# A change to a kernel

A Trainium2 kernel in Tile for eight cores. Each change is traced through the code before it is run; then its result is given, and at the end why.

## The inputs

From the reference program:

~~~python
kernel_name = 'mk_conv_preact_d1_conv_nhwc64_5c4015'
_drawn_inputs = setup_float32
def setup_float32(seed: int = 0):
    np.random.seed(seed)
    _w = jnp.asarray
    def _rec_inputs():
        import jax
        import jax.numpy as jnp
        _gk = jax.random.key(0)
        x = -0.0004039 + 1 * jax.random.normal(jax.random.fold_in(_gk, 1), (1, 512, 384, 64), jnp.float32)
        return x
    x = _rec_inputs()
    def _L0_conv_setup():
        import jax, jax.numpy as jnp
        import numpy as np
        INF = 1000000000.0
        EPS = 1e-05
        def layer_norm(x, g, b):
            mu = jnp.mean(x, axis=-1, keepdims=True)
            var = jnp.mean(jnp.square(x - mu), axis=-1, keepdims=True)
            return (x - mu) * jax.lax.rsqrt(var + EPS) * g + b
        key = jax.random.key(0)
        ks = jax.random.split(key, 12)
        B, S, N = (1, 512, 384)
        c_in, c_hid, c_z, H = (64, 32, 128, 8)
        d = c_hid * H
        sc = lambda fan: 1.0 / np.sqrt(fan)
        return {'m': jax.random.normal(ks[0], (B, S, N, c_in), jnp.float32), 'z': jax.random.normal(ks[1], (B, N, N, c_z), jnp.float32), 'mask': jnp.ones((B, N, N), jnp.float32), 'gamma_m': jnp.ones((c_in,), jnp.float32), 'beta_m': jnp.zeros((c_in,), jnp.float32), 'gamma_z': jnp.ones((c_z,), jnp.float32), 'beta_z': jnp.zeros((c_z,), jnp.float32), 'w_z': jax.random.normal(ks[2], (c_z, H), jnp.float32) * sc(c_z), 'b_z': jnp.zeros((H,), jnp.float32), 'w_v': jax.random.normal(ks[3], (c_in, d), jnp.float32) * sc(c_in), 'b_v': jnp.zeros((d,), jnp.float32), 'w_g': jax.random.normal(ks[4], (c_in, d), jnp.float32) * sc(c_in), 'b_g': jnp.zeros((d,), jnp.float32), 'w_o': jax.random.normal(ks[5], (d, c_in), jnp.float32) * sc(d), 'b_o': jnp.zeros((c_in,), jnp.float32)}
    _L0_conv_all = _L0_conv_setup()
    _L0_conv_in = {k: v for k, v in _L0_conv_all.items() if k in ('z', 'mask', 'gamma_m', 'beta_m', 'gamma_z', 'beta_z', 'w_z', 'b_z', 'w_v', 'b_v', 'w_g', 'b_g', 'w_o', 'b_o', )}
    del _L0_conv_all
    return {
        "x": x,
        "L0_conv_z": _L0_conv_in["z"],
        "L0_conv_mask": _L0_conv_in["mask"],
        "L0_conv_gamma_m": _L0_conv_in["gamma_m"],
        "L0_conv_beta_m": _L0_conv_in["beta_m"],
        "L0_conv_gamma_z": _L0_conv_in["gamma_z"],
        "L0_conv_beta_z": _L0_conv_in["beta_z"],
        "L0_conv_w_z": _L0_conv_in["w_z"],
        "L0_conv_b_z": _L0_conv_in["b_z"],
        "L0_conv_w_v": _L0_conv_in["w_v"],
        "L0_conv_b_v": _L0_conv_in["b_v"],
        "L0_conv_w_g": _L0_conv_in["w_g"],
        "L0_conv_b_g": _L0_conv_in["b_g"],
        "L0_conv_w_o": _L0_conv_in["w_o"],
        "L0_conv_b_o": _L0_conv_in["b_o"],
    }
def setup_float32(seed=0):
    import zlib
    import numpy as np
    out = dict(_drawn_inputs(seed))
    spreads = {'L0_conv_gamma_m': (1.0, 0.6),
     'L0_conv_beta_m': (0.0, 0.1),
     'L0_conv_gamma_z': (1.0, 0.6),
     'L0_conv_beta_z': (0.0, 2.0),
     'L0_conv_b_z': (0.0, 2.0),
     'L0_conv_b_v': (0.0, 0.1),
     'L0_conv_b_g': (0.0, 2.0),
     'L0_conv_b_o': (0.0, 0.1)}
    factors = {}
    for name, (base, spread) in spreads.items():
        noise = np.random.default_rng([zlib.crc32(name.encode()), seed]).standard_normal(out[name].shape)
        drawn = base * np.exp(spread * noise) if base else spread * noise
        out[name] = jnp.asarray(drawn.astype(out[name].dtype))
    for name, factor in factors.items():
        out[name] = (out[name] * factor).astype(out[name].dtype)
    return out
def setup_inputs():
    return {k: jnp.asarray(v).astype(jnp.bfloat16) for k, v in setup_float32(0).items()}
~~~

## The kernel

This version passes the check below. Lines that stand in the diff are not repeated here, as marked.

~~~python
from contextlib import ExitStack
import ml_dtypes
import numpy as np
from concourse import mybir
from concourse.libnrt import ArmIdentity
from concourse.replica_groups import get_dma_mask_from_physical
BF = mybir.dt.bfloat16
F32 = mybir.dt.float32
ET = mybir.EngineType
AF = mybir.ActivationFunctionType
OP = mybir.AluOpType
AX = mybir.AxisListType
S = 64
# ... lines 14 to 22 stand in the diff
    return {
        "x": (None, c, None, None),
        "L0_conv_z": (None, c, None, None),
        "L0_conv_mask": (None, c, None),
    }
def _arm_of_logical():
    return {a.logical: a for a in (ArmIdentity(k, n=128) for k in range(128))}
def kernel(tc, ins, outs):
    nc = tc.nc
    out = outs[0]
    x = ins["x"]
    z = ins["L0_conv_z"]
    mask = ins["L0_conv_mask"]
    arms = _arm_of_logical()
    P64 = np.eye(64) - 1.0 / 64
    P128 = np.eye(128) - 1.0 / 128
    idx = np.arange(128)
    grp = ((idx[:, None] % 64) // 2 == (idx[None, :] % 64) // 2) / 32.0
    pbd = np.kron(np.eye(2), P64)
    pdup = np.concatenate([np.concatenate([P64, P64], 1)] * 2, 0)
    cf = np.concatenate([P128, grp, pbd, pdup], 1).astype(np.float32)
    hot = np.zeros((128, 2, 32))
    for par in range(2):
        for uh in range(2):
            hot[64 * uh:64 * uh + 64, par, 2 * par + uh] = 1.0 / 64
    onesz = np.zeros((128, 4, 32))
    for s_ in range(4):
        onesz[:, s_, 8 * s_:8 * s_ + 8] = 1.0 / 128
    spread = np.zeros((128, 2, 2, 128))
    for hf in range(2):
        for mi2 in range(2):
            for uh in range(2):
                for par in range(2):
                    spread[64 * hf + 32 * mi2 + 2 * par + uh, mi2, uh, 64 * par:64 * par + 64] = 1.0
    sel = np.zeros((128, 3, 4, 4, 8))
    for g_ in range(3):
        for sub in range(4):
            for t_ in range(4):
                sel[16 * g_ + 4 * sub + t_, g_, t_, sub, :] = 1.0
    cb = np.concatenate([a.reshape(128, -1) for a in (hot, onesz, spread, sel)], 1).astype(ml_dtypes.bfloat16)
    cf_t = nc.inline_tensor(cf, name="tab_f32")
    cb_t = nc.inline_tensor(cb, name="tab_bf16")
    with ExitStack() as st:
        cp = st.enter_context(tc.sbuf_pool(name="consts", bufs=1))
# ... lines 67 to 76 stand in the diff
            return vp.tile([128, 3072], BF, tag="v", name=name)
        def col(name):
            return ins["L0_conv_" + name][:].rearrange("(p o) -> p o", o=1)
        nc.scalar.preload_act_table_set("natural_log_exp_and_others")
        identt = cp.tile([128, 128], BF, name="ident")
        nc.gpsimd.memset(identt[:], 0.0)
        nc.gpsimd.affine_select(out=identt[:], in_=identt[:], compare_op=OP.not_equal, fill=1.0, base=0,
                                pattern=[[-1, 128]], channel_multiplier=1)
        ident = identt[:]
        XC = 8
        xa = []
        for i in range(S // XC):
            t = big.tile([96, XC * 256], BF, tag=f"xa{i}", name="xa")
            nc.sync.dma_start(out=t[:].rearrange("p (s f) -> p s f", s=XC),
                              in_=x[0, i * XC:(i + 1) * XC].rearrange("s (p j) c -> p s (j c)", j=4))
            xa.append(t[:].rearrange("p (s j c) -> p s j c", s=XC, j=4))
        vecs = cp.tile([128, 9], BF, name="vecs")
        wz = cp.tile([128, 8], BF, name="wz")
        wvg = cp.tile([64, 512], BF, name="wvg")
        wo = cp.tile([128, 2, 64], BF, name="wo")
        bo = cp.tile([128, 64], BF, name="bo")
        mk = cp.tile([48, N], BF, name="mk")
        cfs = cp.tile([128, 512], F32, name="cfs")
        cbs = cp.tile([128, cb.shape[1]], BF, name="cbs")
        nc.sync.dma_start(out=wz[:], in_=ins["L0_conv_w_z"][:, :])
        nc.sync.dma_start(out=cfs[:], in_=cf_t[:, :])
        nc.sync.dma_start(out=cbs[:], in_=cb_t[:, :])
        nc.sync.dma_start(out=wvg[:, 0:256], in_=ins["L0_conv_w_v"][:, :])
        nc.sync.dma_start(out=wvg[:, 256:512], in_=ins["L0_conv_w_g"][:, :])
        nc.gpsimd.dma_start(out=vecs[:, 2:3], in_=col("gamma_z"))
        nc.gpsimd.dma_start(out=vecs[0:64, 0:1], in_=col("gamma_m"))
        nc.gpsimd.dma_start(out=vecs[0:64, 1:2], in_=col("beta_m"))
        nc.gpsimd.dma_start(out=vecs[:, 3:4], in_=col("beta_z"))
        nc.gpsimd.dma_start(out=vecs[:, 8:9], in_=ins["L0_conv_b_z"][:].rearrange("(o h e) -> o h e", o=1, e=1).to_broadcast([16, 8, 1]))
        nc.gpsimd.dma_start(out=vecs[:, 4:6], in_=ins["L0_conv_b_v"][:].rearrange("(g p) -> p g", g=2))
        nc.gpsimd.dma_start(out=vecs[:, 6:8], in_=ins["L0_conv_b_g"][:].rearrange("(g p) -> p g", g=2))
        p128 = cfs[:, 0:128]
        grpm = cfs[:, 128:256]
        pbdm = cfs[:, 256:384]
        pdupm = cfs[:, 384:512]
        hots = cbs[:, 0:64].rearrange("p (s m) -> p s m", s=2)
        onesz_s = cbs[:, 64:192].rearrange("p (s m) -> p s m", s=4)
# ... lines 119 to 140 stand in the diff
            for uu in range(4):
                for j in range(4):
                    for par in range(2):
                        o_ = (uu % 2) * 384 + j * 96
                        nc.tensor.transpose(pt[64 * par:64 * par + 64, uu // 2, o_:o_ + 96], xa[u4][:, 2 * uu + par, j, :], ident[0:96, 0:96])
            u0 = u4 * 4
            nc.scalar.copy(out=xT[:, u0:u0 + 2, :].rearrange("p u (n j) -> p u j n", j=4),
# ... lines 148 to 289 stand in the diff
                xc = bank2("xc")
                for uh in range(2):
                    for par in range(2):
                        nc.tensor.matmul(xc[64 * uh:64 * uh + 64, par, 0:N], w1[64 * par:64 * par + 64, :],
                                         xT[64 * par:64 * par + 64, 2 * m + uh, :], start=True, stop=True)
# ... lines 295 to 308 stand in the diff
            bc = bank2("bc")
            for uh in range(2):
# ... lines 311 to 354 stand in the diff
            s0 = sum(CHUNKS[:ch])
            for arm in tc.SwitchCoreId([ET.Pool, ET.SP], n=128):
                r = arm.logical % 8
                root = arms[arm.logical - r]
                if r != 0:
                    cc.remote_dma(stag[ch][r].rearrange("s p f -> p s f"), ost[:],
                                  remote_sem=cc.sems[2 + ch], pid=root.pa.pnc, routing_id=root.pa.rid,
                                  dma_engine_mask=get_dma_mask_from_physical(arm.pa.phys, root.pa.phys))
                else:
                    cc.wait_entry_barrier(synchronizes=[stag[ch][:]])
                    n = sum(get_dma_mask_from_physical(arms[arm.logical + k].pa.phys, arm.pa.phys).bit_count() for k in range(1, 8))
                    nc.sync.dma_start(out=out[0, s0:s0 + sc].rearrange("s (p j) c -> p s (j c)", p=128), in_=ost[:])
                    cc.wait_inc(cc.sems[2 + ch], n, acquire=[stag[ch][:]])
                    for k in range(1, 8):
# ... lines 369 to 411 stand in the diff
                    for hg in range(2):
                        nc.tensor.matmul(po[:, par * 192 + j * 64:par * 192 + j * 64 + 64],
                                         og[:, hg, par, :].rearrange("p (n j) -> p j n", j=3)[:, j, :],
# ... lines 415 to 426 stand in the diff
~~~

## The check

Each version is built for the chip and then run in the instruction-level simulator with its race detector on. The run must end, and the outputs must be finite and agree with the reference within bounds. A version can fail by a data race, a semaphore race, a deadlock, NaN or inf, wrong values, a read of memory that it has not written, or a refusal by the build. The simulator fills memory that was never written with NaN and refuses most reads of bytes that still belong to an earlier tile. Tile gives a tile its slot at its first write; tiles of one tag take their slots in the order in which the code first writes them, while other ready work may be reordered; a deadlock over slots is found when the kernel is built. The race detector takes semaphore waits and drains, with what follows from them, as order. Queue order serves between TensorE's matmuls and transposes, except in the row-tile case below; on another engine it does not order a compute instruction's write after an earlier compute instruction's read, whatever the distance. It also counts as data races, when nothing orders them, two engines on one PSUM bank and 32-partition quadrant, reads included; two matmuls from different row tiles of one tiling mode into one bank and quadrant; and two Pool instructions in which different Q7 cores both read or both write the same 16 partitions, the cores being counted from each operand's start partition. A wait on an engine's compute instruction covers its earlier compute instructions. Most reads of SBUF or PSUM bytes last written under another tensor's name are refused, padding included.

## Change 1, to the kernel above

~~~diff
--- before.py
+++ after.py
@@ -14,9 +14,9 @@
 N = 384
 NQ = 48
 H = 8
-CHUNKS = [8] * 7 + [4, 4]
-VBUFS = 9
-LOOKAHEAD = 8
+CHUNKS = [8] * 7 + [4, 2, 2]
+VBUFS = 7
+LOOKAHEAD = 4
 NOSYNC = mybir.DependencyInfo(mybir.DependencyClass.NoSync, mybir.DependencyReason.DATA)
 def input_shard_spec():
     c = ("core_a", "core_b", "hbm")
@@ -67,10 +67,14 @@
         big = st.enter_context(tc.sbuf_pool(name="big", bufs=1))
         vp = st.enter_context(tc.sbuf_pool(name="vp", bufs=VBUFS))
         lp = st.enter_context(tc.sbuf_pool(name="lp", bufs=2))
-        psA = st.enter_context(tc.psum_pool(name="psA", bufs=4))
         psB = st.enter_context(tc.psum_pool(name="psB", bufs=2))
+        ps0 = ExitStack()
+        psC = ps0.enter_context(tc.psum_pool(name="psC", bufs=3))
+        psM = ps0.enter_context(tc.psum_pool(name="psM", bufs=1))
         def bank(name, dt=F32, w=512):
-            return psA.tile([128, w], dt, tag="a1", name=name)
+            return psM.tile([128, w], dt, tag="m1", name=name)
+        def accbank(name):
+            return psC.tile([128, 512], F32, tag="acc", name=name)
         def bank2(name, dt=F32, w=512):
             return psB.tile([128, 2, w], dt, tag="b2", name=name)
         def vtile(name):
@@ -119,22 +123,24 @@
         spreads = cbs[:, 192:704].rearrange("p (a u m) -> p a u m", a=2, u=2)
         sels = cbs[:, 704:1088].rearrange("p (g m) -> p g m", g=3)
         stats_all = cp.tile([128, 8, 2], F32, name="stats_all")
-        w_all = big.tile([128, 8, 3, H, NQ], BF, name="w_all")
+        w_all = big.tile([128, 3, 8, 3, H, 16], BF, name="w_all")
         stag = [nc.dram_tensor(f"stag{i}", [8, sc, 128, 192], BF, kind="Internal") for i, sc in enumerate(CHUNKS)]
         cc = st.enter_context(tc.collective(
             replica_groups=[list(range(8))],
-            shared_outs=[stats_all[:], w_all[:]] + [t[:] for t in stag],
-            sems=2 + len(CHUNKS)))
+            shared_outs=[stats_all[:]] + [w_all[:, g_] for g_ in range(3)] + [t[:] for t in stag],
+            sems=4 + len(CHUNKS)))
         zts = [vtile("zt") for _ in range(6)]
         def zload(c8):
             nc.sync.dma_start(out=zts[c8][:].rearrange("p (q f) -> p q f", q=8),
                               in_=z[0, c8 * 8:c8 * 8 + 8].rearrange("q (p j) c -> p q (j c)", j=3))
-        for c8 in range(3):
+        nc.sync.dma_start(out=mk[:], in_=mask[0])
+        for c8 in range(6):
             zload(c8)
-        nc.sync.dma_start(out=mk[:], in_=mask[0])
+        st.enter_context(tc.manual_schedule(engines={ET.PE, ET.Activation, ET.DVE}))
         xT = big.tile([128, 32, N], BF, name="xT")
-        bst = cp.tile([128, 24, 6], F32, name="bst")
-        acc = cp.tile([128, 2, 8], F32, name="acc")
+        bst = cp.tile([128, 28, 6], F32, name="bst")
+        acc = cp.tile([128, 2, 4], F32, name="acc")
+        nbn = 0
         junk = cp.tile([128, N], BF, name="junk")
         for u4 in range(8):
             pt = bank2("xt", BF, 1024)
@@ -148,142 +154,97 @@
                            in_=pt[:, 0, 0:768].rearrange("p (u j n) -> p u j n", u=2, j=4))
             nc.scalar.copy(out=xT[:, u0 + 2, :].rearrange("p (n j) -> p j n", j=4),
                            in_=pt[:, 1, 0:384].rearrange("p (j n) -> p j n", j=4))
-            nc.scalar.activation(out=xT[:, u0 + 3, :].rearrange("p (n j) -> p j n", j=4),
-                                 in_=pt[:, 1, 384:768].rearrange("p (j n) -> p j n", j=4), func=AF.Copy, accum_out=acc[:, 0, u4:u4 + 1])
-            nc.scalar.activation(out=junk[:], in_=pt[:, 1, 384:768], func=AF.Square, accum_out=acc[:, 1, u4:u4 + 1])
-            for uu in range(3):
-                lastbn = nc.vector.bn_stats(out=bst[:, u4 * 3 + uu, :], in_=xT[:, u0 + uu, :])
+            dst = xT[:, u0 + 3, :].rearrange("p (n j) -> p j n", j=4)
+            src = pt[:, 1, 384:768].rearrange("p (j n) -> p j n", j=4)
+            if u4 % 2:
+                nc.scalar.activation(out=dst, in_=src, func=AF.Copy, accum_out=acc[:, 0, u4 // 2:u4 // 2 + 1])
+                nc.scalar.activation(out=junk[:], in_=pt[:, 1, 384:768], func=AF.Square, accum_out=acc[:, 1, u4 // 2:u4 // 2 + 1])
+            else:
+                nc.scalar.copy(out=dst, in_=src)
+            for uu in range(4 - u4 % 2):
+                nc.vector.bn_stats(out=bst[:, nbn, :], in_=xT[:, u0 + uu, :])
+                nbn += 1
         mv = cp.tile([128, 4], F32, name="mv")
         nc.vector.bn_aggr(out=mv[:, 0:2], in_=bst[:].rearrange("p a b -> p (a b)"))
         nc.vector.scalar_tensor_tensor(out=mv[:, 1:2], in0=mv[:, 0:1], scalar=mv[:, 0:1], in1=mv[:, 1:2], op0=OP.mult, op1=OP.add)
         nc.vector.tensor_reduce(out=mv[:, 2:4], in_=acc[:], axis=AX.X, op=OP.add)
         nc.vector.tensor_scalar(out=mv[:, 2:4], in0=mv[:, 2:4], scalar1=1.0 / (32 * N), scalar2=None, op0=OP.mult)
         mine = cp.tile([128, 2], F32, name="mine")
-        imine = nc.vector.scalar_tensor_tensor(out=mine[:], in0=mv[:, 0:2], scalar=0.75, in1=mv[:, 2:4], op0=OP.mult, op1=OP.add)
+        nc.vector.scalar_tensor_tensor(out=mine[:], in0=mv[:, 0:2], scalar=28.0 / 32, in1=mv[:, 2:4], op0=OP.mult, op1=OP.add)
         i1 = cc.remote_dma_broadcast_einops(stats_all[:], mine[:], remote_sem=cc.sems[0], repeat="R p f -> S p R f")
         cc.wait_inc(cc.sems[0], i1, acquire=[stats_all[:]])
-        for c8 in range(3, 6):
-            nc.gpsimd.tensor_copy(out=zts[c8][0:1, 0:1], in_=mine[0:1, 0:1])
-            zload(c8)
         nc.gpsimd.dma_start(out=wo[:], in_=ins["L0_conv_w_o"][:, :].rearrange("(g p) c -> p g c", g=2))
         nc.gpsimd.dma_start(out=bo[:], in_=ins["L0_conv_b_o"][:].rearrange("(o c) -> o c", o=1).to_broadcast([128, 64]))
-        setup = ExitStack()
-        setup.enter_context(tc.issue_after(imine.ins))
         eps = cp.tile([128, 1], F32, name="eps")
         nc.vector.memset(eps[:], 1e-5)
         vf = cp.tile([128, 9], F32, name="vf")
         gwz = cp.tile([128, 8], F32, name="gwz")
         nc.vector.tensor_copy(out=vf[:, 2:3], in_=vecs[:, 2:3])
         nc.vector.tensor_scalar(out=gwz[:], in0=wz[:], scalar1=vf[:, 2:3], scalar2=None, op0=OP.mult)
-        pwz = bank2("pwz")[:, 0, :]
+        pwz = bank("pwz")
         nc.tensor.matmul(pwz[:, 0:8], p128, gwz[:], start=True, stop=True)
         wzp = cp.tile([128, 4, 32], BF, name="wzp")
         nc.gpsimd.memset(wzp[:], 0.0)
         for s_ in range(4):
             nc.vector.tensor_copy(out=wzp[:, s_, 8 * s_:8 * s_ + 8], in_=pwz[:, 0:8])
-        lnexp = []
-        mt = cp.tile([128, 3, N], F32, name="mt")
-        wmine = cp.tile([128, 3, H, NQ], BF, name="wmine")
-        zst = ExitStack()
-        zp = zst.enter_context(tc.sbuf_pool(name="zp", bufs=2))
-        zs = zst.enter_context(tc.sbuf_pool(name="zs", bufs=1))
-        lgs = []
-        def zgroup(g_):
-            pl, pm, pe = bank("pl"), bank("pm"), bank("pe")
-            for c4 in range(4):
-                zt = zts[2 * g_ + c4 // 2][:].rearrange("p (q j c) -> p q j c", q=8, j=3)
-                pz = bank2("pz", BF, 1024)
-                for q_ in range(4):
-                    for j in range(3):
-                        o_ = (q_ % 2) * 384 + j * 128
-                        nc.tensor.transpose(pz[:, q_ // 2, o_:o_ + 128], zt[:, (c4 % 2) * 4 + q_, j, :], ident)
-                zT = zp.tile([128, 4, N], BF, name="zT")
-                sq = zp.tile([128, 4, N], BF, name="sqz")
-                nc.vector.tensor_copy(out=zT[:].rearrange("p (a b) n -> p a (b n)", a=2), in_=pz[:, :, 0:768])
-                if c4 == 1:
-                    nc.gpsimd.tensor_tensor(out=sq[:], in0=zT[:], in1=zT[:], op=OP.mult)
-                else:
-                    nc.scalar.activation(out=sq[:], in_=zT[:], func=AF.Square)
-                for (pp, lhs, rhs) in ((pl, wzp, zT), (pm, onesz_s, zT), (pe, onesz_s, sq)):
-                    for t_ in range(4):
-                        nc.tensor.matmul(pp[32 * t_:32 * t_ + 32, 0:N], lhs[:, c4, :], rhs[:, t_, :], start=(c4 == 0), stop=(c4 == 3))
-            m2 = zs.tile([128, N], F32, name="m2")
-            nc.scalar.activation(out=m2[:], in_=pm[:, 0:N], func=AF.Square)
-            va = zs.tile([128, N], F32, name="va")
-            nc.vector.tensor_tensor(out=va[:], in0=pe[:, 0:N], in1=m2[:], op=OP.subtract)
-            sdz = zs.tile([128, N], F32, name="sdz")
-            nc.scalar.activation(out=sdz[:], in_=va[:], func=AF.Ln, bias=eps[:])
-            rz = zs.tile([128, N], F32, name="rz")
-            nc.scalar.activation(out=rz[:], in_=sdz[:], func=AF.Exp, scale=-0.5)
-            lg = zs.tile([128, N], F32, name="lg")
-            lg2 = zs.tile([128, N], F32, tag=f"lg2{g_}", name="lg2")
-            nmx = zs.tile([128, 1], F32, tag=f"nmx{g_}", name="nmx")
-            nc.vector.tensor_tensor(out=lg[:], in0=pl[:, 0:N], in1=rz[:], op=OP.mult)
-            nc.vector.scalar_tensor_tensor(out=lg2[:], in0=lg[:], scalar=bz[:], in1=mt[:, g_, :], op0=OP.add, op1=OP.add)
-            nc.vector.tensor_reduce(out=nmx[:], in_=lg2[:], axis=AX.X, op=OP.max, negate=True)
-            ex = zs.tile([128, N], F32, name="ex")
-            sm = zs.tile([128, 1], F32, name="sm")
-            lnexp.append(nc.scalar.activation(out=ex[:], in_=lg2[:], func=AF.Exp, bias=nmx[:], accum_out=sm[:]))
-            rs = zs.tile([128, 1], F32, name="rs")
-            nc.vector.reciprocal(out=rs[:], in_=sm[:])
-            wn = zs.tile([128, N], BF, name="wn")
-            nc.vector.tensor_scalar(out=wn[:].rearrange("p (n j) -> p j n", j=3), in0=ex[:].rearrange("p (j n) -> p j n", j=3), scalar1=rs[:], scalar2=None, op0=OP.mult)
-            pw = bank2("pw", BF, 1024)[:, 0, :]
-            for kt in range(3):
-                nc.tensor.transpose(pw[:, kt * 128:kt * 128 + 128], wn[:, kt * 128:kt * 128 + 128], ident)
-            for kt in range(3):
-                nc.vector.tensor_copy(
-                    out=wmine[:, kt, :, g_ * 16:g_ * 16 + 16].rearrange("p h (s t) -> p t s h", t=4),
-                    in_=pw[:, kt * 128:kt * 128 + 128].rearrange("p (t s h) -> p t s h", t=4, s=4))
         wzr = cp.tile([128, 16, 8], BF, name="wzr")
         nc.gpsimd.tensor_copy(out=wzr[:], in_=wz[:].rearrange("p (o h) -> p o h", o=1).to_broadcast([128, 16, 8]))
-        pbz = bank2("pbz")[:, 0, :]
+        pbz = bank("pbz")
         nc.tensor.matmul(pbz[:, 0:1], wzr[:].rearrange("p t h -> p (t h)"), vecs[:, 3:4], start=True, stop=True)
         bz = cp.tile([128, 1], F32, name="bz")
         nc.vector.tensor_tensor(out=bz[:], in0=pbz[:, 0:1], in1=vecs[:, 8:9], op=OP.add)
-        for g_ in range(3):
-            pmk = bank2("pmk")[:, 0, :]
-            nc.tensor.matmul(pmk[:, 0:N], sels[0:48, g_, :], mk[:].rearrange("p (n j) -> p j n", j=3), start=True, stop=True)
-            nc.vector.tensor_scalar(out=mt[:, g_, :], in0=pmk[:, 0:N], scalar1=-1.0, scalar2=1e9, op0=OP.add, op1=OP.mult)
-        zgroup(0)
+        mt = cp.tile([128, 3, N], F32, name="mt")
         gwm = cp.tile([64, 512], F32, name="gwm")
-        nc.vector.tensor_copy(out=vf[0:64, 0:1], in_=vecs[0:64, 0:1])
-        nc.vector.tensor_scalar(out=gwm[:], in0=wvg[:], scalar1=vf[0:64, 0:1], scalar2=None, op0=OP.mult)
-        pwc = bank2("pwc")[:, 0, :]
-        nc.tensor.matmul(pwc[:, :], pdupm[0:64, :], gwm[:], start=True, stop=True)
         wc = cp.tile([128, 512], F32, name="wc")
-        nc.vector.tensor_copy(out=wc[:], in_=pwc[:])
-        pb0 = bank2("pb0")[:, 0, :]
-        for b_ in range(4):
-            nc.tensor.matmul(pb0[:, b_:b_ + 1], wvg[:, 128 * b_:128 * b_ + 128], vecs[0:64, 1:2], start=True, stop=True)
         b0 = cp.tile([128, 4], F32, name="b0")
-        nc.vector.tensor_tensor(out=b0[:], in0=pb0[:, 0:4], in1=vecs[:, 4:8], op=OP.add)
-        setup.close()
+        def setup2():
+            for g_ in range(3):
+                pmk = bank("pmk")
+                nc.tensor.matmul(pmk[:, 0:N], sels[0:48, g_, :], mk[:].rearrange("p (n j) -> p j n", j=3), start=True, stop=True)
+                nc.vector.tensor_scalar(out=mt[:, g_, :], in0=pmk[:, 0:N], scalar1=-1.0, scalar2=1e9, op0=OP.add, op1=OP.mult)
+                yield
+            nc.vector.tensor_copy(out=vf[0:64, 0:1], in_=vecs[0:64, 0:1])
+            nc.vector.tensor_scalar(out=gwm[:], in0=wvg[:], scalar1=vf[0:64, 0:1], scalar2=None, op0=OP.mult)
+            yield
+            pwc = bank("pwc")
+            nc.tensor.matmul(pwc[:, :], pdupm[0:64, :], gwm[:], start=True, stop=True)
+            nc.vector.tensor_copy(out=wc[:], in_=pwc[:])
+            yield
+            pb0 = bank("pb0")
+            for b_ in range(4):
+                nc.tensor.matmul(pb0[:, b_:b_ + 1], wvg[:, 128 * b_:128 * b_ + 128], vecs[0:64, 1:2], start=True, stop=True)
+            nc.vector.tensor_tensor(out=b0[:], in0=pb0[:, 0:4], in1=vecs[:, 4:8], op=OP.add)
+            yield
         ssum = cp.tile([128, 2], F32, name="ssum")
-        nc.vector.tensor_reduce(out=ssum[:], in_=stats_all[:].rearrange("p r f -> p f r"), axis=AX.X, op=OP.add)
-        pg = bank2("pg")[:, 0, :]
-        nc.tensor.matmul(pg[:, 0:2], grpm, ssum[:], start=True, stop=True)
         gst = cp.tile([128, 6], F32, name="gst")
-        nc.vector.tensor_copy(out=gst[:, 0:2], in_=pg[:, 0:2])
-        nc.vector.tensor_scalar(out=gst[:, 2:3], in0=gst[:, 0:1], scalar1=-1.0, scalar2=None, op0=OP.mult)
-        nc.vector.scalar_tensor_tensor(out=gst[:, 3:4], in0=gst[:, 2:3], scalar=gst[:, 0:1], in1=gst[:, 1:2], op0=OP.mult, op1=OP.add)
         gsd = cp.tile([128, 1], F32, name="gsd")
-        nc.scalar.activation(out=gsd[:], in_=gst[:, 3:4], func=AF.Ln, bias=eps[:])
-        nc.scalar.activation(out=gst[:, 4:5], in_=gsd[:], func=AF.Exp, scale=-0.5)
-        nc.vector.tensor_tensor(out=gst[:, 5:6], in0=gst[:, 2:3], in1=gst[:, 4:5], op=OP.mult)
+        w1 = cp.tile([128, 64], BF, name="w1")
+        bvec = cp.tile([128, 1], F32, name="bvec")
+        weff = cp.tile([128, 512], BF, name="weff")
         negm, rgn = gst[:, 2:3], gst[:, 4:5]
-        w1 = cp.tile([128, 64], BF, name="w1")
-        nc.vector.tensor_scalar(out=w1[:], in0=pdupm[:, 0:64], scalar1=rgn, scalar2=None, op0=OP.mult)
-        pbs = bank2("pbs")[:, 0, :]
-        nc.tensor.matmul(pbs[:, 0:1], pbdm, gst[:, 5:6], start=True, stop=True)
-        bvec = cp.tile([128, 1], F32, name="bvec")
-        nc.vector.tensor_copy(out=bvec[:], in_=pbs[:, 0:1])
-        weff = cp.tile([128, 512], BF, name="weff")
-        nc.vector.tensor_scalar(out=weff[:], in0=wc[:], scalar1=rgn, scalar2=None, op0=OP.mult)
+        def gnstat():
+            nc.vector.tensor_reduce(out=ssum[:], in_=stats_all[:].rearrange("p r f -> p f r"), axis=AX.X, op=OP.add)
+            pg = bank("pg")
+            nc.tensor.matmul(pg[:, 0:2], grpm, ssum[:], start=True, stop=True)
+            yield
+            nc.vector.tensor_copy(out=gst[:, 0:2], in_=pg[:, 0:2])
+            nc.vector.tensor_scalar(out=gst[:, 2:3], in0=gst[:, 0:1], scalar1=-1.0, scalar2=None, op0=OP.mult)
+            nc.vector.scalar_tensor_tensor(out=gst[:, 3:4], in0=gst[:, 2:3], scalar=gst[:, 0:1], in1=gst[:, 1:2], op0=OP.mult, op1=OP.add)
+            nc.scalar.activation(out=gsd[:], in_=gst[:, 3:4], func=AF.Ln, bias=eps[:])
+            yield
+            nc.scalar.activation(out=gst[:, 4:5], in_=gsd[:], func=AF.Exp, scale=-0.5)
+            nc.vector.tensor_tensor(out=gst[:, 5:6], in0=gst[:, 2:3], in1=gst[:, 4:5], op=OP.mult)
+            nc.vector.tensor_scalar(out=w1[:], in0=pdupm[:, 0:64], scalar1=rgn, scalar2=None, op0=OP.mult)
+            yield
+            pbs = bank("pbs")
+            nc.tensor.matmul(pbs[:, 0:1], pbdm, gst[:, 5:6], start=True, stop=True)
+            nc.vector.tensor_copy(out=bvec[:], in_=pbs[:, 0:1])
+            yield
+            nc.vector.tensor_scalar(out=weff[:], in0=wc[:], scalar1=rgn, scalar2=None, op0=OP.mult)
+            yield
         vq = {}
-        rstds = []
+        rstds = [lp.tile([128, N], BF, tag=f"rstd{mg}", bufs=1, name="rstd") for mg in range(4)]
         def lnvar(mg):
-            va = bank("va")
             sqs = []
             for mi in range(4):
                 m = 4 * mg + mi
@@ -295,14 +256,17 @@
                 sq = lp.tile([128, 2, N], BF, name="sq", bufs=8)
                 nc.scalar.activation(out=sq[:], in_=xc[:, :, 0:N], func=AF.Square, bias=bvec[:])
                 sqs.append(sq)
+                yield
+            va = bank("va")
             for par in range(2):
                 for mi in range(4):
                     nc.tensor.matmul(va[32 * mi:32 * mi + 32, 0:N], hots[:, par, :], sqs[mi][:, par, :], start=(par == 0), stop=(par == 1))
             lnv = lp.tile([128, N], F32, name="lnv")
+            yield
             nc.scalar.activation(out=lnv[:], in_=va[:, 0:N], func=AF.Ln, bias=eps[:])
-            rstd = lp.tile([128, N], BF, tag=f"rstd{mg}", bufs=1, name="rstd")
-            lnexp.append(nc.scalar.activation(out=rstd[:], in_=lnv[:], func=AF.Exp, scale=-0.5))
-            rstds.append(rstd)
+            yield
+            nc.scalar.activation(out=rstds[mg][:], in_=lnv[:], func=AF.Exp, scale=-0.5)
+            yield
         def lnmul(m):
             mg, mi = m // 4, m % 4
             hf = 64 * (mi // 2)
@@ -311,44 +275,149 @@
                 nc.tensor.matmul(bc[:, uh, 0:N], spreads[hf:hf + 64, mi % 2, uh, :], rstds[mg][hf:hf + 64, :], start=True, stop=True)
             xs = xT[:, 2 * m:2 * m + 2, :]
             nc.vector.scalar_tensor_tensor(out=xs, in0=xs, scalar=negm, in1=bc[:, :, 0:N], op0=OP.add, op1=OP.mult)
-        def v_proj(m):
-            lnmul(m)
-            vt = vtile("v")
-            v = vt[:].rearrange("p (b i d) -> p b i d", b=2, i=6)
-            for half in range(3):
-                pv = bank2("pv")
-                for a in range(2):
-                    i = half * 2 + a
-                    uh, kt = i // 3, i % 3
-                    for par in range(2):
-                        nc.tensor.matmul(pv[:, par, a * 256:a * 256 + 256],
-                                         xT[64 * par:64 * par + 64, 2 * m + uh, kt * 128:kt * 128 + 128],
-                                         weff[64 * par:64 * par + 64, 0:256], start=True, stop=True)
-                src = pv[:]
-                dst = v[:, :, half * 2:half * 2 + 2, :].rearrange("p b a d -> p b (a d)")
-                if half == 2 and m % 2 == 0:
-                    nc.vector.tensor_copy(out=dst, in_=src)
-                else:
-                    nc.scalar.copy(out=dst, in_=src)
-            vq[m] = v
-        zgroup(1)
-        zgroup(2)
+        def v_part(m, half, on_dve):
+            if half == 0:
+                vq[m] = vtile("v")[:].rearrange("p (b i d) -> p b i d", b=2, i=6)
+            v = vq[m]
+            pv = bank2("pv")
+            for a in range(2):
+                i = half * 2 + a
+                uh, kt = i // 3, i % 3
+                for par in range(2):
+                    nc.tensor.matmul(pv[:, par, a * 256:a * 256 + 256],
+                                     xT[64 * par:64 * par + 64, 2 * m + uh, kt * 128:kt * 128 + 128],
+                                     weff[64 * par:64 * par + 64, 0:256], start=True, stop=True)
+            dst = v[:, :, half * 2:half * 2 + 2, :].rearrange("p b a d -> p b (a d)")
+            if on_dve:
+                nc.vector.tensor_copy(out=dst, in_=pv[:])
+            else:
+                nc.scalar.copy(out=dst, in_=pv[:])
+        def vunits(m):
+            return [lambda: lnmul(m)] + [lambda h_=h_: v_part(m, h_, False) for h_ in range(3)]
+        wmine = [cp.tile([128, 3, H, 16], BF, name=f"wmine{g_}") for g_ in range(3)]
+        zst = ExitStack()
+        zp = zst.enter_context(tc.sbuf_pool(name="zp", bufs=3))
+        zs = zst.enter_context(tc.sbuf_pool(name="zs", bufs=2))
+        zTs, sqz, accs = {}, {}, {}
+        def ztrans(c):
+            zt = zts[c // 2][:].rearrange("p (q j c) -> p q j c", q=8, j=3)
+            pz = bank2("pz", BF, 1024)
+            for q_ in range(4):
+                for j in range(3):
+                    o_ = (q_ % 2) * 384 + j * 128
+                    nc.tensor.transpose(pz[:, q_ // 2, o_:o_ + 128], zt[:, (c % 2) * 4 + q_, j, :], ident)
+            zTs[c] = zp.tile([128, 4, N], BF, name="zT")
+            nc.vector.tensor_copy(out=zTs[c][:].rearrange("p (a b) n -> p a (b n)", a=2), in_=pz[:, :, 0:768])
+        def zsquare(c):
+            sqz[c] = zp.tile([128, 4, N], BF, name="sqz", bufs=4)
+            if c in (1, 4, 7):
+                nc.gpsimd.tensor_tensor(out=sqz[c][:], in0=zTs[c][:], in1=zTs[c][:], op=OP.mult)
+            else:
+                nc.scalar.activation(out=sqz[c][:], in_=zTs[c][:], func=AF.Square)
+        def zmm(which, c):
+            g_, c4 = c // 4, c % 4
+            if c4 == 0:
+                accs[which, g_] = accbank("z" + which)
+            lhs, rhs = {"l": (wzp, zTs), "m": (onesz_s, zTs), "e": (onesz_s, sqz)}[which]
+            for t_ in range(4):
+                nc.tensor.matmul(accs[which, g_][32 * t_:32 * t_ + 32, 0:N], lhs[:, c4, :], rhs[c][:, t_, :], start=(c4 == 0), stop=(c4 == 3))
+        lgt = {}
+        def soft_a(g_):
+            pl, pm, pe = accs["l", g_], accs["m", g_], accs["e", g_]
+            m2 = zs.tile([128, N], F32, name="m2")
+            nc.scalar.activation(out=m2[:], in_=pm[:, 0:N], func=AF.Square)
+            yield
+            va = zs.tile([128, N], F32, name="zva")
+            nc.vector.tensor_tensor(out=va[:], in0=pe[:, 0:N], in1=m2[:], op=OP.subtract)
+            yield
+            sdz = zs.tile([128, N], F32, tag="m2", name="sdz")
+            nc.scalar.activation(out=sdz[:], in_=va[:], func=AF.Ln, bias=eps[:])
+            yield
+            rz = zs.tile([128, N], F32, tag="zva", name="rz")
+            nc.scalar.activation(out=rz[:], in_=sdz[:], func=AF.Exp, scale=-0.5)
+            yield
+            lgt[g_] = zs.tile([128, N], F32, name="lg")
+            nc.vector.tensor_tensor(out=lgt[g_][:], in0=pl[:, 0:N], in1=rz[:], op=OP.mult)
+        def soft_b(g_):
+            lg2 = zs.tile([128, N], F32, name="lg2")
+            nmx = zs.tile([128, 1], F32, name="nmx")
+            nc.vector.scalar_tensor_tensor(out=lg2[:], in0=lgt[g_][:], scalar=bz[:], in1=mt[:, g_, :], op0=OP.add, op1=OP.add)
+            yield
+            nc.vector.tensor_reduce(out=nmx[:], in_=lg2[:], axis=AX.X, op=OP.max, negate=True)
+            yield
+            ex = zs.tile([128, N], F32, tag="lg", name="ex")
+            sm = zs.tile([128, 1], F32, name="sm")
+            nc.scalar.activation(out=ex[:], in_=lg2[:], func=AF.Exp, bias=nmx[:], accum_out=sm[:])
+            yield
+            rs = zs.tile([128, 1], F32, name="rs")
+            nc.vector.reciprocal(out=rs[:], in_=sm[:])
+            wn = zs.tile([128, N], BF, name="wn")
+            nc.vector.tensor_scalar(out=wn[:].rearrange("p (n j) -> p j n", j=3), in0=ex[:].rearrange("p (j n) -> p j n", j=3), scalar1=rs[:], scalar2=None, op0=OP.mult)
+            yield
+            pw = bank("pw", BF, 1024)
+            for kt in range(3):
+                nc.tensor.transpose(pw[:, kt * 128:kt * 128 + 128], wn[:, kt * 128:kt * 128 + 128], ident)
+            yield
+            for kt in range(3):
+                nc.vector.tensor_copy(
+                    out=wmine[g_][:, kt].rearrange("p h (s t) -> p t s h", t=4),
+                    in_=pw[:, kt * 128:kt * 128 + 128].rearrange("p (t s h) -> p t s h", t=4, s=4))
+            n_ = cc.remote_dma_broadcast_einops(
+                w_all[:, g_].rearrange("p r a b c -> p r (a b c)"), wmine[g_][:].rearrange("p a b c -> p (a b c)"),
+                remote_sem=cc.sems[1 + g_], repeat="R p f -> S p R f")
+            cc.wait_inc(cc.sems[1 + g_], n_, acquire=[w_all[:, g_]])
+            yield
+        threads = []
+        def tick():
+            for t_ in threads[:2]:
+                if next(t_, 0) == 0:
+                    threads.remove(t_)
+        def ln_thread():
+            yield from gnstat()
+            for mg in range(4):
+                yield from lnvar(mg)
+        threads.append(setup2())
+        ztrans(0)
+        zsquare(0)
+        ztrans(1)
+        zsquare(1)
+        lnt = ln_thread()
+        for c in range(12):
+            g_ = c // 4
+            if c == 7:
+                threads.append(lnt)
+            if c + 2 < 12:
+                ztrans(c + 2)
+                zsquare(c + 2)
+                tick()
+            zmm("l", c)
+            zmm("m", c)
+            tick()
+            if c > 0 and c % 4:
+                zmm("e", c - 1)
+            tick()
+            if c % 4 == 3:
+                zmm("e", c)
+                for _ in soft_a(g_):
+                    tick()
+                threads.insert(0, soft_b(g_))
+        while threads:
+            tick()
         zst.close()
-        i2 = cc.remote_dma_broadcast_einops(
-            w_all[:].rearrange("p r a b c -> p r (a b c)"), wmine[:].rearrange("p a b c -> p (a b c)"),
-            remote_sem=cc.sems[1], repeat="R p f -> S p R f")
-        cc.wait_inc(cc.sems[1], i2, acquire=[w_all[:]])
-        for mg in range(4):
-            lnvar(mg)
+        ps0.close()
         x2 = []
         for i in range(S // XC):
             t = big.tile([128, XC * 192], BF, tag=f"xa{i}", name="x2")
-            nc.gpsimd.tensor_copy(out=t[0:1, 0:1], in_=w_all[0:1, 0, 0, 0, 0:1])
+            nc.gpsimd.tensor_copy(out=t[0:1, 0:1], in_=w_all[0:1, 2, 0, 0, 0, 0:1])
             nc.sync.dma_start(out=t[:].rearrange("p (s f) -> p s f", s=XC),
                               in_=x[0, i * XC:(i + 1) * XC].rearrange("s (p j) c -> p s (j c)", j=3))
             x2.append(t[:].rearrange("p (s f) -> p s f", s=XC))
+        psA = st.enter_context(tc.psum_pool(name="psA", bufs=4))
+        def bank(name):
+            return psA.tile([128, 512], F32, tag="a1", name=name)
         for m in range(LOOKAHEAD):
-            v_proj(m)
+            for u_ in vunits(m):
+                u_()
         ap = st.enter_context(tc.sbuf_pool(name="ap", bufs=2))
         def send(ch, ost):
             sc = CHUNKS[ch]
@@ -369,43 +438,44 @@
                         nc.sync.dma_start(
                             out=out[0, k * S + s0:k * S + s0 + sc].rearrange("s q c -> (s q c)").rearrange("(a b) -> a b", a=128),
                             in_=stag[ch][k].rearrange("s p f -> (s p f)").rearrange("(a b) -> a b", a=128))
-        ch, left, ost, pending = 0, CHUNKS[0], None, []
-        for pr in range(32):
-            if pr % 2 == 0 and pr // 2 + LOOKAHEAD < 16:
-                v_proj(pr // 2 + LOOKAHEAD)
+        gts, ogs = {}, {}
+        state = {"ch": 0, "left": CHUNKS[0], "ost": None}
+        pending = []
+        def gate(pr, hg):
+            if pr >= 32:
+                return
+            if hg == 0:
+                gts[pr] = ap.tile([128, 2, 2, N], BF, name="g", bufs=3)
+            pgt = bank2("pgt")
+            for par in range(2):
+                nc.tensor.matmul(pgt[:, par, 0:N], weff[64 * par:64 * par + 64, 256 + 128 * hg:384 + 128 * hg],
+                                 xT[64 * par:64 * par + 64, pr, :], start=True, stop=True)
+            nc.scalar.activation(out=gts[pr][:, hg], in_=pgt[:, :, 0:N], func=AF.Sigmoid, bias=b0[:, 2 + hg:3 + hg])
+        def attend(pr, par, hg):
             m, uh = pr // 2, pr % 2
-            v = vq[m]
-            g = ap.tile([128, 2, 2, N], BF, name="g")
-            for hg in range(2):
-                pgt = bank2("pgt")
-                for par in range(2):
-                    nc.tensor.matmul(pgt[:, par, 0:N], weff[64 * par:64 * par + 64, 256 + 128 * hg:384 + 128 * hg],
-                                     xT[64 * par:64 * par + 64, pr, :], start=True, stop=True)
-                sig = nc.scalar.activation(out=g[:, hg], in_=pgt[:, :, 0:N], func=AF.Sigmoid, bias=b0[:, 2 + hg:3 + hg])
-                for prev in (lnexp if lnexp else [last]):
-                    tc.add_manual_dep(sig.ins, prev.ins.name, NOSYNC, reason="one activation table switch")
-                lnexp.clear()
-                last = sig
-            og = ap.tile([128, 2, 2, N], BF, name="og")
-            for par in range(2):
-                for hg in range(2):
-                    pa = bank("pa")
-                    for kt in range(3):
-                        for hl in range(4):
-                            h = hg * 4 + hl
-                            nc.tensor.matmul(pa[32 * hl:32 * hl + 32, 0:N].rearrange("p (r q) -> p r q", r=8),
-                                             v[:, par, uh * 3 + kt, 32 * h:32 * h + 32],
-                                             w_all[:, :, kt, h, :], start=(kt == 0), stop=(kt == 2))
-                    nc.vector.scalar_tensor_tensor(out=og[:, hg, par, :], in0=pa[:, 0:N], scalar=b0[:, hg:hg + 1],
-                                                   in1=g[:, hg, par, :], op0=OP.add, op1=OP.mult)
+            if par == 0 and hg == 0:
+                ogs[pr] = ap.tile([128, 2, 2, N], BF, name="og")
+            pa = bank("pa")
+            for kt in range(3):
+                for hl in range(4):
+                    h = hg * 4 + hl
+                    nc.tensor.matmul(pa[32 * hl:32 * hl + 32, 0:N].rearrange("p (r g q) -> p r g q", r=8, g=3),
+                                     vq[m][:, par, uh * 3 + kt, 32 * h:32 * h + 32],
+                                     w_all[:, :, :, kt, h, :].rearrange("p g r q -> p r g q"), start=(kt == 0), stop=(kt == 2))
+            nc.vector.scalar_tensor_tensor(out=ogs[pr][:, hg, par, :], in0=pa[:, 0:N], scalar=b0[:, hg:hg + 1],
+                                           in1=gts[pr][:, hg, par, :], op0=OP.add, op1=OP.mult)
+        def project(pr):
+            ch, left = state["ch"], state["left"]
             if left == CHUNKS[ch]:
-                ost = ap.tile([128, CHUNKS[ch], 192], BF, name="ost", bufs=3)
+                state["ost"] = ap.tile([128, CHUNKS[ch], 192], BF, name="ost", bufs=3)
+            ost = state["ost"]
             s_in = CHUNKS[ch] - left
             x2b = ap.tile([128, 2, 192], BF, name="x2b")
             s0 = 2 * pr
             nc.gpsimd.tensor_tensor(out=x2b[:].rearrange("p s (j c) -> p (s j) c", c=64),
                                     in0=x2[s0 // XC][:, s0 % XC:s0 % XC + 2, :].rearrange("p s (j c) -> p (s j) c", c=64),
                                     in1=bo[:].rearrange("p (o c) -> p o c", o=1).to_broadcast([128, 6, 64]), op=OP.add)
+            og = ogs.pop(pr)
             po = bank("po")
             for par in range(2):
                 for j in range(3):
@@ -415,12 +485,27 @@
                                          wo[:, hg, :], start=(hg == 0), stop=(hg == 1))
             nc.vector.tensor_tensor(out=ost[:, s_in:s_in + 2, :].rearrange("p s f -> p (s f)"), in0=po[:, 0:384],
                                     in1=x2b[:].rearrange("p s f -> p (s f)"), op=OP.add)
-            left -= 2
+            state["left"] = left - 2
             if pending:
                 send(*pending.pop())
-            if left == 0:
+            if state["left"] == 0:
                 pending.append((ch, ost))
-                ch += 1
-                left = CHUNKS[ch] if ch < len(CHUNKS) else 0
+                state["ch"] = ch + 1
+                state["left"] = CHUNKS[ch + 1] if ch + 1 < len(CHUNKS) else 0
+        gate(0, 0)
+        gate(0, 1)
+        extra = []
+        for pr in range(32):
+            if pr % 2 == 0 and pr // 2 + LOOKAHEAD < 16:
+                extra += vunits(pr // 2 + LOOKAHEAD)
+            for par in range(2):
+                gate(pr + 1, par)
+                if extra:
+                    extra.pop(0)()
+                attend(pr, par, 0)
+                attend(pr, par, 1)
+                if par == 0 and pr > 0:
+                    project(pr - 1)
+        project(31)
         for p_ in pending:
             send(*p_)
~~~

### Trace

1. The hunks in order.
   - Constants: `CHUNKS` becomes 7×8, 4, 2, 2; `VBUFS` 7; `LOOKAHEAD` 4.
   - PSUM pools: `psA` is replaced early by `psC` (3) and `psM` (1).
   - Collective: `w_all` is split by group, `sems=4 + len(CHUNKS)`, all `zload`s come early, and a `manual_schedule` covers PE, Activation and DVE.
   - Statistics: `bst` has 28 rows, `acc` 4 columns.
   - Setup, `gnstat`, `lnvar`, `soft_a` and `soft_b` become generators; `tick()` advances all but `soft_a`.
   - Broadcasts: three of them, on `cc.sems[1 + g_]`.
   - Main loop: rewritten as `gate`, `attend`, `project`. The body of `send` between the last two large hunks is not altered.

2. Chunks and statistics. 56+4+2+2 = 64 = `S`, and every chunk is even, so `project` steps by 2 without crossing. `range(4 - u4 % 2)` gives 4,3,4,3,...: 28 rows, matching `bst`. Odd `u4` fills `acc` columns 0 to 3. The weights are 28/32 and 1/(32·384) over 4 units, so the mean is right.

3. PSUM space. `psB` has 2 slots of 4 KiB (4 banks), `psC` 3, `psM` 1: eight banks. After `ps0.close()` the new `psA` takes 4. This fits.

4. SBUF space. `big` is about 75.8 KB, `vp` 43.0, `lp` 18.4, `zp` 21.5, `zs` about 14, `consts` about 21: near 194 KB against roughly 213 KB. The later `ap` pool (about 26 KB) replaces `zp` and `zs`. No shortage.

5. Can the single `m1` slot deadlock under a fixed engine order? `pg`, `va` and `pw` each span a `yield`. Ticks by hand:
   - c=0 and 1: six steps of `setup2`; c=2 removes it.
   - After c=3 `soft_b(0)` is inserted. c=4 runs its steps 1–3; c=5 steps 4–6, with `pw` written in step 5 and read in step 6, alone.
   - c=7 appends `lnt`: `pg` is written in its first tick and read in its second; the four `soft_a` ticks do `pbs`, `weff` and two `xc`. `soft_b(1)` is then inserted.
   - c=8: (1, xc), (2, xc), (3, `va` written). c=9: (4, Ln reads `va`), (5 writes `pw`, Exp), (6 reads `pw`, xc).
   - c=10: two more `xc`, and `soft_b(1)` ends. c=11: xc, then `va`; its Ln comes in the first `soft_a(2)` tick.
   - Afterwards `soft_b(2)` meets mg 2 in the same phase as at c=8: `va` is read one tick before `pw`.
   
   No two `m1` tiles overlap in trace order, so the slot closes.

6. Other rotating tags.
   - `zT` has 3 slots: `ztrans(c+2)` needs the slot of c−1, last read by `zmm("m", c-1)` one iteration earlier.
   - `sqz` has 4: at trip c the live ones are c−1 to c+2. The boundary c=5 writes sqz[7] over sqz[3], read at c=3.
   - `psC` order is l, m, e per group; group 1 begins at c=4, after `soft_a(0)` has read all three.
   - `vp`: six `zt` tiles plus one. The `v` tiles come after the last z transposes, and at most about six `v` are live against 7.
   - `g` has 3 slots for pr and pr+1; `og` 2 for pr−1 and pr, and `project(pr-1)` comes before `og` of pr+1. All close.

7. New operands. The Pool squares for c in 1, 4, 7 touch only SBUF, which Pool can reach. `attend`'s moving operand has three free dims (r, g, q = 8·3·16 = 384) and its output matches. `pmk`, `pwc` and the rest go to PSUM from PE. The four `va` column strips are in different quadrants at one row tile per `hots` operand of 128 rows. Nothing illegal.

8. Semaphores, by index. `sems[0]` serves the statistics. The broadcasts use `remote_sem=cc.sems[1 + g_]` with `cc.wait_inc(cc.sems[1 + g_], n_, acquire=[w_all[:, g_]])`: indices 1, 2, 3. The count was raised to `4 + len(CHUNKS)`, which would fit chunks beginning at 4. The unaltered `send` has `remote_sem=cc.sems[2 + ch]` and `cc.wait_inc(cc.sems[2 + ch], n, acquire=[stag[ch][:]])`. So chunk 0 uses index 2, the same as group 1, and chunk 1 uses index 3, the same as group 2. Indices 12 and 13 are never used. Before the change w_all used only index 1, and chunks began at 2 without overlap.

9. Does anything order the two uses on the root? Take index 3. The root broadcasts group 2 and waits until the eight cores' group 2 data has arrived. A sender, say core 5, can run `attend` once its own copies of all groups have arrived, then finishes chunks 0 and 1 and writes `stag[1]` on the root, incrementing the root's `sems[3]`. Core 5 received core 6's broadcast at its own memory; that says nothing about when core 6's broadcast lands at the root. The non-root arm has only `cc.remote_dma`, with no wait on the root's group 2 arrivals; the `wait_entry_barrier` call stands in the root's arm, and no later message goes from root to sender. So chunk 1 increments can count toward the root's group 2 wait, which then passes with part of `w_all[:, 2]` missing. The Trainium skill warns of this arithmetic for DMAs sharing one semaphore in flight: later completions fill the count of an earlier wait, hence one semaphore per slot.

10. Index 2. If Pool issues in code order, root's group 2 broadcast follows its group 1 wait, and senders need that broadcast before chunk 0, so a causal chain may exist there. Pool is not in the `manual_schedule` set. Index 3 has no such later message, and its finding does not depend on it.

11. Weighing. The slot schedule, space, shapes and statistics hold. The shared `sems[3]` leaves remote chunk increments unordered with the root's wait for group 2, in the code of every schedule; a detector that looks at ordering should flag it even if the values come out right. Early data in `w_all` would be a consequence. The forecast is a semaphore race.

Verdict before the run: it fails with a semaphore race (chance of passing: 4 in 100).

### Result

The version failed with a semaphore race.

~~~text
concourse.bass_interp.WorkerRaceCondition: Worker process crashed during simulation: 1 (exit code 1)
Worker 1 raised bass_rust.SemaphoreRace: core 2 (I-1856) increments semaphore 103:collective_2_88 from 16 to 32 and is ordered neither after PE (I-25154)'s wait for it >= 16 nor after core 0 (I-1016) (incremented it to 2), core 6 (I-1016) (incremented it to 4), core 4 (I-1016) (incremented it to 6), core 5 (I-1016) (incremented it to 8), core 3 (I-1016) (incremented it to 10), core 2 (I-1016) (incremented it to 12), core 1 (I-1016) (incremented it to 14), core 7 (I-1016) (incremented it to 16), which that wait counted: on hardware it may land first and be what that wait saw instead.
~~~

## Trying a fix

Step 8 found the overlap. Semaphore 103, `collective_2_88`, is likely `cc.sems[2]`: the eight I-1016 increments of 2 are group 1's broadcast, which PE I-25154 awaits at 16; core 2's I-1856, from 16 to 32, is likely chunk 0's `remote_dma`. Index 3 has the same slip.

~~~diff
--- before.py
+++ after.py
@@ -428,5 +428,5 @@
                 if r != 0:
                     cc.remote_dma(stag[ch][r].rearrange("s p f -> p s f"), ost[:],
-                                  remote_sem=cc.sems[2 + ch], pid=root.pa.pnc, routing_id=root.pa.rid,
+                                  remote_sem=cc.sems[4 + ch], pid=root.pa.pnc, routing_id=root.pa.rid,
                                   dma_engine_mask=get_dma_mask_from_physical(arm.pa.phys, root.pa.phys))
                 else:
@@ -434,5 +434,5 @@
                     n = sum(get_dma_mask_from_physical(arms[arm.logical + k].pa.phys, arm.pa.phys).bit_count() for k in range(1, 8))
                     nc.sync.dma_start(out=out[0, s0:s0 + sc].rearrange("s (p j) c -> p s (j c)", p=128), in_=ost[:])
-                    cc.wait_inc(cc.sems[2 + ch], n, acquire=[stag[ch][:]])
+                    cc.wait_inc(cc.sems[4 + ch], n, acquire=[stag[ch][:]])
                     for k in range(1, 8):
                         nc.sync.dma_start(
~~~

The ten chunks take indices 4 to 13, inside the 14 that `4 + len(CHUNKS)` allocates, while 0 to 3 stay with the statistics and the three groups. Each semaphore then has one use, and both ends of a send move together. No memory is added. What remains is a fault that the early stop hid, in the rewritten main loop or the final chunks; the trace shows the slots closing there, so passing is likely. Chance of passing: 86 in 100.

The patched version passed the check.

The run confirms that the base of 4 at both ends of the send removes the reported race, and no second fault appears in the check; the patched version was not run on a chip. The patch gives up no part of the change. Both printed uses of the chunk index are mended, and the code shows no other place.

## Why change 1 failed

An increment that a wait does not count but that could satisfy it must be ordered after that wait, or after the increments which that wait counted; the message itself states this rule. A chunk needs its sender's own copies of the groups only, and nothing orders it after the root's wait or after the group increments there. Before the change `w_all` used index 1 alone, so chunks that began at 2 were separate.

No printed run shows stale `w_all` being read, and the chunk follows four pairs of attention on the sender, but that is distance and not order: on hardware its increment may land first, as the message says.

The trace in hindsight. The forecast before the run was right, and step 8 decided it.

Step 9 is false in "The root broadcasts group 2 and waits until": `cc.wait_inc` executes nothing, and the wait falls on the later reads of `w_all`: PE's matmuls in `attend` and, for group 2, also the Pool `tensor_copy` in the `x2` loop, which comes after the broadcast.

Step 10 is false in "root's group 2 broadcast follows its group 1 wait": no Pool wait for group 1 exists there, so the possible causal chain falls away and index 2 races too. The message likely names that pair, while step 11 leaned on index 3.

The patched version keeps the pools and the tick schedule, and its pass supports steps 4 and 5.

To carry over. When a change splits one collective into several that take consecutive semaphore indices, recheck every other user of the array for overlap; raising the total count does not move their base index.
